# A change to a kernel

A Trainium2 kernel in raw Bass. Each change is traced through the code before it is run; then its result is given, and at the end why.

## The inputs

The reference program's inputs, by name, type and shape:

~~~text
L0_attn_x: float32 [1, 2048, 512]
L0_attn_W_qkv: float32 [512, 1536]
L0_attn_b_qkv: float32 [1536]
L0_attn_W_out: float32 [512, 512]
L0_attn_b_out: float32 [512]
L0_ffn_W1: float32 [2048, 512]
L0_ffn_W2: float32 [512, 2048]
L0_ffn_W3: float32 [2048, 512]
L0_c: float32 [1, 512]
L0_wmod: float32 [512, 3072]
L1_attn_Wq: float32 [512, 512]
L1_attn_bq: float32 [512]
L1_attn_Wk: float32 [512, 512]
L1_attn_bk: float32 [512]
L1_attn_Wv: float32 [512, 512]
L1_attn_bv: float32 [512]
L1_attn_Wo: float32 [512, 512]
L1_attn_bo: float32 [512]
L1_ffn_gate_w: float32 [1408, 512]
L1_ffn_up_w: float32 [1408, 512]
L1_ffn_down_w: float32 [512, 1408]
L1_ffn_gate_s: float32 [1408]
L1_ffn_up_s: float32 [1408]
L1_ffn_down_s: float32 [512]
L1_c: float32 [1, 512]
L1_wmod: float32 [512, 3072]
~~~

## The kernel

This version passes the check below. Parts that the changes do not touch are left out, as marked.

~~~python
from contextlib import ExitStack
import concourse.bass as bass
from concourse import mybir
F32 = mybir.dt.float32
F32R = mybir.dt.float32r
BF16 = mybir.dt.bfloat16
ALU = mybir.AluOpType
ACT = mybir.ActivationFunctionType
AX_X = mybir.AxisListType.X
P = 128
S = 2048
D = 512
HEADS = 16
HD = D // HEADS
G = HEADS // 4
KT = D // P
T = S // P
NB = S // 512
TB = 512 // P
H0 = 2048
H1 = 1408
LN_EPS = 1e-5
# ... lines 23 to 28 stand in the diff
        def sb(ctx, name, shape, dt=F32):
            return ctx.enter_context(nc.sbuf_tensor(name, shape, dt))
        held = {}
        def sem(ctx, name):
            def give_back():
                nc.clear_and_free_semaphores(held.pop(id(ctx)))
                nc.all_engine_barrier()
            if id(ctx) not in held:
                held[id(ctx)] = []
                if ctx is not whole:
                    ctx.callback(give_back)
            held[id(ctx)].append(nc.alloc_semaphore(name))
            return held[id(ctx)][-1]
        def dram(name, shape, dt=F32):
            return nc.dram_tensor(name, shape, dt).ap()
        stored = sem(whole, "output_stored")
        banks = whole.enter_context(nc.psum_tensor("banks", [P, 8, 512], F32))
        bank = [banks[:, i, :] for i in range(8)]
# ... lines 47 to 53 stand in the diff
        tokens_b = sb(whole, "tokens_b", [P, T * D])
        early = sb(whole, "early_weights", [P, KT * D])
        early_loaded = sem(whole, "early_loaded")
        early_square = early[:].rearrange("p (k d) -> p k d", k=KT)
        early_pair = early[:].rearrange("p (m k d) -> p m k d", m=2, k=KT)
        early_gate = sb(whole, "early_gate", [P, D])
        OUT0, FFN0, QUERY1, OUT1, FFN1 = 32, 64, 80, 112, 144
        x = tokens_a
        SA, CA, GA, SB, CB, GB = range(6)
        q_hi, q_lo, k_hi, k_lo = (dram(n, [G, P, S]) for n in ("q_hi", "q_lo", "k_hi", "k_lo"))
        w2_mixed = dram("w2_mixed", [H0, D])
        gates = dram("gates", [2 * 2, D])
        max_dram = dram("max_dram", [2, 2 * 4 * TB, P])
        def tile_rows(ap):
            return ap.rearrange("(t p) d -> p t d", p=P)
        def load_early_projection(sp, w, layer):
            sp.dma_start(early_square, tile_rows(w)).then_inc(early_loaded, 16)
            sp.dma_start(early_gate[:], gates[2 * layer:2 * layer + 1, :].broadcast_to([P, D])).then_inc(early_loaded, 16)
        def load_early_pair(sp, gate_w, up_w):
            for m, w in enumerate((gate_w, up_w)):
                sp.dma_start(early_pair[:, m, :, :], tile_rows(w)[:, :, 0:2 * P]).then_inc(early_loaded, 16)
        class Norm:
            def __init__(self, ctx, tag, src, shift, scale, ht_hi, ht_lo, used=None, zbufs=2):
                self.used = used
                self.src, self.shift, self.scale, self.ht = src, shift, scale, (ht_hi, ht_lo)
                self.stats = sb(ctx, tag + "stats", [P, TB, 6])
                self.mv = sb(ctx, tag + "mv", [P, 2, TB, 2])
                self.ve = sb(ctx, tag + "ve", [P, 2, TB])
                self.std = sb(ctx, tag + "std", [P, 2, TB])
# ... lines 83 to 93 left out
            def cols(self, b):
                at = 512 * (b % 2 if self.used else b)
                return slice(at, at + 512)
# ... lines 97 to 99 left out
            def stats_vector(self, dve, b, halves=(0, 1)):
# ... lines 101 to 107 left out
                nc.vector.tensor_scalar(self.ve[:, q, :], self.mv[:, q, :, 1], LN_EPS, None,
                                        ALU.add).then_inc(self.stats_done, 1)
# ... lines 110 to 134 left out
            def h_scalar(self, act, b):
                def hi(k):
# ... lines 137 to 140 left out
                    nc.scalar.copy(self.ht[0][:, k, self.cols(b)], self.h[:, i % 2, :]).then_inc(self.hi_ready, 1)
                for k in range(KT):
# ... lines 143 to 146 left out
                    nc.scalar.activation(self.h[:, i % 2, :], bank[i % 2][:], ACT.Identity,
                                         bias=self.shift[:, k:k + 1],
                                         scale=self.scale[:, k:k + 1]).then_inc(self.h_ready, 1)
                    if k % 2:
                        hi(k - 1)
            def split_vector(self, dve, b):
                for k in range(KT):
                    i, cols = KT * b + k, self.cols(b)
                    if k % 2:
                        dve.wait_ge(self.h_ready, i + 1)
                        nc.vector.tensor_copy(self.ht[0][:, k, cols], self.h[:, i % 2, :]).then_inc(self.hi_ready, 1)
                    dve.wait_ge(self.hi_ready, i + 1)
                    nc.vector.tensor_tensor(self.ht[1][:, k, cols], self.h[:, i % 2, :],
                                            self.ht[0][:, k, cols], ALU.subtract).then_inc(self.ht_ready, 1)
        HALF = 6
        def product(dst, lhs, rhs, n, first=True, last=True, before=None):
            for i in range(n):
                if before:
                    before(i)
                lh, ll = lhs(i)
                rh, rl = rhs(i)
                nc.tensor.matmul(dst, lh, rh, start=(first and i == 0), stop=False)
                nc.tensor.matmul(dst, lh, rl, start=False, stop=False)
                mm = nc.tensor.matmul(dst, ll, rh, start=False, stop=(last and i == n - 1))
            return mm
        with ExitStack() as ctx:
            x0 = tokens_b[:, :].rearrange("p (t d) -> p t d", t=T)
            v = tokens_a
            w_raw = [v[:, TB * i:TB * i + TB, :] for i in range(2)] + [early_square]
            wmod = [v[:, TB * (2 + i):TB * (3 + i), :] for i in range(2)]
            ht_hi = sb(ctx, "ht_hi", [P, KT, 2 * 512], F32R)
            ht_lo = sb(ctx, "ht_lo", [P, KT, 2 * 512], F32R)
            w_hi = sb(ctx, "qkv_w_hi", [P, 3, KT, D], F32R)
            w_lo = sb(ctx, "qkv_w_lo", [P, 3, KT, D], F32R)
            bias_cols = sb(ctx, "qk_bias", [P, 2 * G])
# ... lines 182 to 188 stand in the diff
            cwide = sb(ctx, "cwide", [P, 2, KT, 32])
            mod_parts = sb(ctx, "mod_parts", [P, 2, D])
            gate_rows = sb(ctx, "gate_rows", [P, 2, 2, D])
            gate_sign = sb(ctx, "gate_sign", [P, D])
            gate_size = sb(ctx, "gate_size", [P, D])
            x_loaded = [sem(ctx, f"x_loaded{b}") for b in range(NB)]
            w_loaded = [sem(ctx, f"w_loaded{i}") for i in range(3)]
            w_chunk_loaded = [sem(ctx, f"w_chunk_loaded{k}") for k in range(KT)]
            bias_loaded = sem(ctx, "bias_loaded")
            c_loaded = sem(ctx, "c_loaded")
            const_loaded = sem(ctx, "const_loaded")
            picks_loaded = sem(ctx, "picks_loaded")
            const_ready = sem(ctx, "const_ready")
            csilu_ready = sem(ctx, "csilu_ready")
            cwide_ready = sem(ctx, "cwide_ready")
            wmod_loaded = [sem(ctx, f"wmod_loaded{i}") for i in range(2)]
            mod_mm = sem(ctx, "mod_mm")
            mod_copied = sem(ctx, "mod_copied")
            mod_sum = sem(ctx, "mod_sum")
            mod_read = sem(ctx, "mod_read")
            gate_step = sem(ctx, "gate_step")
            gates_stored = sem(ctx, "gates_stored")
            w_hi_ready = sem(ctx, "w_hi_ready")
            w_ready = sem(ctx, "w_ready")
            qkv_done = sem(ctx, "qkv_done")
            qk_hi_ready = sem(ctx, "qk_hi_ready")
            qkv_out = sem(ctx, "qkv_out")
            qk_lo_ready = sem(ctx, "qk_lo_ready")
            qk_stored = [sem(ctx, f"qk_stored{i}") for i in range(2)]
            PER = 2 * G + TB
            norm = Norm(ctx, "n1_", lambda b, t: x0[:, TB * b + t, :], mod_cols[:, 0, SA, :],
                        mod_cols[:, 0, CA, :], ht_hi, ht_lo,
                        used=lambda act, b: act.wait_ge(qkv_done, PER * (b - 1)))
            VECTORS = [(l, vec) for l in range(2) for vec in (SA, CA, SB, CB, GA, GB)]
            def block_order(b, item, modulate, hooks):
                for m in range(PER):
                    item(b, m)
                    q = PER * b + m
                    if q < 2 * (len(VECTORS) - 2):
                        modulate(q)
                    if m in hooks and b + 1 < NB:
                        hooks[m](b + 1)
            with nc.Block() as block:
                @block.sync
                def _(sp):
                    xt = tile_rows(a["L0_attn_x"])
                    def load_mod(i):
                        l, vec = VECTORS[i]
                        if i >= 2:
                            sp.wait_ge(mod_mm, i - 1)
                        w = a[("L0_wmod", "L1_wmod")[l]][:, vec * D:(vec + 1) * D]
                        sp.dma_start(wmod[i % 2], tile_rows(w)).then_inc(wmod_loaded[i % 2], 16)
                    def load_x(b):
                        rows = slice(TB * b, TB * b + TB)
                        sp.dma_start(x0[:, rows, :], xt[:, rows, :]).then_inc(x_loaded[b], 16)
                    sp.dma_start(ccol[:, 0, :], a["L0_c"]).then_inc(c_loaded, 16)
                    sp.dma_start(ccol[:, 1, :], a["L1_c"]).then_inc(c_loaded, 16)
# ... lines 246 to 252 stand in the diff
                    sp.dma_start(bias_cols[:], a["qk_bias"]).then_inc(bias_loaded, 16)
                    sp.dma_start(bias_v[:], a["v_bias"].broadcast_to([P, D])).then_inc(bias_loaded, 16)
                    load_x(1)
                    sp.dma_start(w_raw[1], tile_rows(a["w_qkv"][1])).then_inc(w_loaded[1], 16)
                    sp.dma_start(w_raw[2], tile_rows(a["w_qkv"][2])).then_inc(w_loaded[2], 16)
                    load_x(2)
                    load_x(3)
                    for i in range(2, len(VECTORS)):
                        load_mod(i)
                @block.gpsimd
                def _(pool):
                    for e in range(NB * 2 * G):
                        b, m = e // (2 * G), e % (2 * G)
                        hi, lo = ((q_hi, q_lo), (k_hi, k_lo))[m // G]
                        cols = slice(512 * b, 512 * b + 512)
                        pool.wait_ge(qk_hi_ready, e + 1)
                        pool.dma_start(hi[m % G, :, cols], out_hi[:, e % 2, :].bitcast(F32)).then_inc(qk_stored[e % 2], 16)
                        pool.wait_ge(qk_lo_ready, e + 1)
                        pool.dma_start(lo[m % G, :, cols], out_lo[:, e % 2, :].bitcast(F32)).then_inc(qk_stored[e % 2], 16)
                    pool.wait_ge(gate_step, 4 * 4)
                    pool.dma_start(gates.rearrange("(one r) d -> one r d", one=1),
                                   gate_rows[0:1, :, :, :].rearrange("p l g d -> p (l g) d")).then_inc(gates_stored, 16)
                    pool.wait_ge(gates_stored, 16)
                    for i in range(2):
                        pool.wait_ge(qk_stored[i], 32 * NB * G)
                @block.tensor
                def _(pe):
                    def modulate(q):
                        i, second = 2 + q // 2, q % 2
                        (sums if second else products)(i)
                    def products(i):
# ... lines 284 to 289 left out
                        for k in range(KT):
                            mm = nc.tensor.matmul(bank[6][32 * k:32 * k + 32, :], cwide[:, l, k, :],
                                                  wmod[i % 2][:, k, :], start=True, stop=True)
                        mm.then_inc(mod_mm, 1)
                    def sums(i):
# ... lines 295 to 300 left out
                        if vec in (GA, GB):
                            mm = nc.tensor.matmul(bank[7][:], picks[:], mod_parts[:, i % 2, :], start=True, stop=True)
                        else:
                            for k in range(KT):
                                mm = nc.tensor.matmul(bank[7][:, k:k + 1], mod_parts[:, i % 2, P * k:P * k + P],
                                                      picks[:, 0:1], start=True, stop=True)
                        mm.then_inc(mod_sum, 1)
                    def item(b, m):
# ... lines 309 to 318 left out
                        dst = bank[2 + n % 4][:]
                        if m < 2 * G:
                            i, c = m // G, slice(P * (m % G), P * (m % G) + P)
                            mm = product(dst, lambda k: (w_hi[:, i, k, c], w_lo[:, i, k, c]),
                                         lambda k: (ht_hi[:, k, cols], ht_lo[:, k, cols]), KT,
                                         before=chunk_ready if m == 0 else None)
                        else:
                            at = cols.start + P * (m - 2 * G)
                            c = slice(at, at + P)
                            mm = product(dst, lambda k: (ht_hi[:, k, c], ht_lo[:, k, c]),
                                         lambda k: (w_hi[:, 2, k, :], w_lo[:, 2, k, :]), KT)
                        mm.then_inc(qkv_done, 1)
# ... lines 331 to 333 left out
                    pe.wait_ge(const_ready, 1)
# ... lines 335 to 381 left out
                def _(dve):
# ... lines 383 to 386 left out
                    def take_sum(i):
                        l, vec = VECTORS[i]
                        dve.wait_ge(mod_sum, i + 1)
                        if vec not in (GA, GB):
                            nc.vector.tensor_scalar(mod_cols[:, l, vec, :], bank[7][:, 0:KT],
                                                    1.0 if vec in (CA, CB) else 0.0, None,
                                                    ALU.add).then_inc(mod_read, 1)
# ... lines 394 to 402 left out
                        nc.vector.scalar_tensor_tensor(out=gate_rows[:, l, int(vec == GB), :], in0=gate_sign[:],
                                                       scalar=-1.0, in1=gate_size[:], op0=ALU.add,
# ... lines 405 to 407 left out
                    def item(b, m):
                        n = PER * b + m
                        src = bank[2 + n % 4][:]
                        if m < 2 * G:
# ... lines 412 to 417 left out
                            nc.vector.scalar_tensor_tensor(out=out_lo[:, e % 2, :], in0=src,
                                                           scalar=bias_cols[:, m:m + 1], in1=out_hi[:, e % 2, :],
                                                           op0=ALU.add, op1=ALU.subtract).then_inc(qkv_out, 1)
                            dve.wait_ge(qkv_out, n + 1)
                            dve.sem_inc(qk_lo_ready, 1)
                        else:
                            dve.wait_ge(qkv_done, n + 1)
                            if b == 2 and m == 2 * G:
                                dve.wait_ge(mod_mm, len(VECTORS))
                            nc.vector.tensor_tensor(v[:, TB * b + m - 2 * G, :], src, bias_v[:],
                                                    ALU.add).then_inc(qkv_out, 1)
                    def stats(b):
                        dve.wait_ge(x_loaded[b], 16)
                        norm.stats_vector(dve, b)
                    def weights(i):
                        if i == 0:
                            for k in range(KT):
                                dve.wait_ge(w_hi_ready, k + 1)
                                nc.vector.tensor_tensor(w_lo[:, 0, k, :], w_raw[0][:, k, :], w_hi[:, 0, k, :],
                                                        ALU.subtract).then_inc(w_ready, 1)
                            return
                        dve.wait_ge(w_hi_ready, KT + i)
                        nc.vector.tensor_tensor(w_lo[:, i, :, :], w_raw[i], w_hi[:, i, :, :],
                                                ALU.subtract).then_inc(w_ready, 1)
                    dve.wait_ge(csilu_ready, 1)
                    nc.vector.tensor_copy(cwide[:], csilu[:].unsqueeze(3).broadcast_to([P, 2, KT, 32])).then_inc(cwide_ready, 1)
                    dve.wait_ge(x_loaded[0], 16)
                    norm.stats_vector(dve, 0)
                    norm.z_vector(dve, 0)
                    dve.wait_ge(const_loaded, 16)
# ... lines 448 to 455 stand in the diff
                    norm.split_vector(dve, 0)
                    weights(1)
                    weights(2)
                    for b in range(NB):
                        block_order(b, item, modulate, {1: stats, 3: lambda nb: norm.z_vector(dve, nb),
                                                        HALF - 1: lambda nb: norm.split_vector(dve, nb)})
        ctx0 = tokens_b[:, :].rearrange("p (g t) -> p g t", g=G)
        with ExitStack() as ctx:
            v = tokens_a
            QS = 4
            kst = sb(ctx, "kst", [P, 2, 4, S], F32R)
            qst = sb(ctx, "qst", [P, QS, 4, 512], F32R)
            probs = sb(ctx, "probs", [P, 3, 2, 512])
# ... lines 469 to 474 stand in the diff
            o_copy = sb(ctx, "o_copy", [P, 512])
            sum_copy = sb(ctx, "sum_copy", [P, 512])
            FW = 64
            fw = [sb(ctx, f"fw{i}", [P, H0 // P, FW]) for i in range(2)]
            NQ = G * NB
            k_loaded = [[sem(ctx, f"k_loaded{i}_{j}") for j in range(NB)] for i in range(2)]
            q_loaded = [sem(ctx, f"q_loaded{i}") for i in range(QS)]
            max_stored = [sem(ctx, f"max_stored{i}") for i in range(QS)]
            ones_ready = sem(ctx, "ones_ready")
            max_mm = sem(ctx, "max_mm")
            max_read = sem(ctx, "max_read")
            max_chain = sem(ctx, "max_chain")
            rows_ready = sem(ctx, "max_rows_ready")
            rows_stored = sem(ctx, "max_rows_stored")
            score_mm = sem(ctx, "score_mm")
            exp_done = sem(ctx, "exp_done")
            pv_done = sem(ctx, "pv_done")
            copied = sem(ctx, "copied")
            o_copied = sem(ctx, "o_copied")
            rec_done = sem(ctx, "rec_done")
            ctx_done = sem(ctx, "ctx_done")
            fw_loaded = sem(ctx, "fw_loaded")
            fw_step = sem(ctx, "fw_step")
            fw_stored = sem(ctx, "fw_stored")
            def slots_before(n):
                g, j = divmod(n, NB)
                return g * (4 * TB * NB * (NB + 1) // 2 + NB) + 4 * TB * j * (j + 1) // 2 + j
            def pairs_before(n):
                g, j = divmod(n, NB)
                return g * (2 * TB * NB * (NB + 1) // 2) + 2 * TB * j * (j + 1) // 2
            LEAD = 6
            PRELUDE = slots_before(1) + 10
            def schedule():
                done, rested = PRELUDE, set()
                goals = [(pairs_before(n) - LEAD, slots_before(n + 1)) for n in range(1, NQ)]
                turns = [goal - 1 for _, goal in goals]
                for n in range(NQ):
                    for i in range(pairs_before(n + 1) - pairs_before(n)):
                        at = pairs_before(n) + i
                        need = [-(-(goal - done) // max(by - at, 1)) for by, goal in goals if goal > done]
                        now = max([0] + need)
                        for turn in turns:
                            if done < turn < done + now:
                                now = turn - done
                            elif done == turn:
                                now = 1 if turn in rested else 0
                                rested.add(turn)
                        yield n, i, range(done, done + now)
                        done += now
            def slot_of(slot):
                n = max(m for m in range(NQ) if slots_before(m) <= slot)
                return n, slot - slots_before(n)
# ... lines 527 to 532 stand in the diff
                        if n == QS:
                            load_early_projection(sp, a["w_out0"], 0)
                        if n >= QS:
                            sp.wait_ge(score_mm, 2 * pairs_before(n - QS + 1))
                        if g >= 2 and j == 0:
                            sp.wait_ge(score_mm, 2 * pairs_before(NB * (g - 1)))
                        for part, (qs, ks) in enumerate(((q_hi, k_hi), (q_hi, k_lo), (q_lo, k_hi))):
                            rows = slice(HD * part, HD * part + HD)
                            sp.dma_start(qst[rows, n % QS, :, :].bitcast(F32),
                                         qs[g, :, cols].rearrange("(h d) t -> d h t", h=4)).then_inc(q_loaded[n % QS], 16)
                            sp.dma_start(kst[rows, g % 2, :, cols].bitcast(F32),
                                         ks[g, :, cols].rearrange("(h d) t -> d h t", h=4)).then_inc(k_loaded[g % 2][j], 16)
                @block.gpsimd
                def _(pool):
                    w2 = a["w2t"].rearrange("(c p) d -> p c d", p=P)
                    w2m = w2_mixed.rearrange("(c p) d -> p c d", p=P)
                    def butterflies(s):
                        cols = slice(FW * s, FW * s + FW)
                        if s:
                            pool.wait_ge(fw_stored, 16 * s)
                        pool.dma_start(fw[0][:], w2[:, :, cols]).then_inc(fw_loaded, 16)
                        pool.wait_ge(fw_loaded, 16 * (s + 1))
                        for r in range(4):
                            half = 1 << r
                            src = fw[r % 2][:].rearrange("p (a b h) d -> p a b (h d)", b=2, h=half)
                            dst = fw[1 - r % 2][:].rearrange("p (a b h) d -> p a b (h d)", b=2, h=half)
                            nc.gpsimd.tensor_tensor(dst[:, :, 0, :], src[:, :, 0, :], src[:, :, 1, :], ALU.add).then_inc(fw_step, 1)
                            nc.gpsimd.tensor_tensor(dst[:, :, 1, :], src[:, :, 0, :], src[:, :, 1, :], ALU.subtract).then_inc(fw_step, 1)
                            pool.wait_ge(fw_step, 8 * s + 2 * r + 2)
                        pool.dma_start(w2m[:, :, cols], fw[0][:]).then_inc(fw_stored, 16)
                    nc.gpsimd.memset(ones[:], 1.0).then_inc(ones_ready, 1)
                    for g in range(2):
                        for j in range(NB):
                            pool.wait_ge(ones_ready, NB * g + j + 1)
                            nc.gpsimd.memset(kst[BIASROW:BIASROW + 2, g, :, 512 * j:512 * j + 512].bitcast(F32),
                                             1.0).then_inc(ones_ready, 1)
                    for n in range(NQ):
                        pool.wait_ge(rows_ready, n + 1)
                        if n >= QS:
                            pool.wait_ge(score_mm, 2 * pairs_before(n - QS + 1))
                        pool.dma_start(max_dram[n % 2], max_rows[:, n % 2, :].bitcast(F32)).then_inc(rows_stored, 16)
                        pool.wait_ge(rows_stored, 16 * (n + 1))
                        pool.dma_start(qst[BIASROW:BIASROW + 2, n % QS, :, :].bitcast(F32),
                                       max_dram[n % 2].rearrange("(part h t) q -> part h (t q)", part=2, h=4)
                                       ).then_inc(max_stored[n % QS], 16)
                        if 2 <= n < 2 + D // FW:
                            butterflies(n - 2)
                    pool.wait_ge(fw_stored, 16 * (D // FW))
                @block.tensor
                def _(pe):
                    def max_step(n, i):
                        g, j = divmod(n, NB)
                        slot = slots_before(n) + i
                        dst = bank[slot % 3]
                        if i == 0:
                            pe.wait_ge(q_loaded[n % QS], 48 * (n // QS + 1))
                            pe.wait_ge(k_loaded[g % 2][j], 48 * (g // 2 + 1))
                        if slot >= 3:
                            pe.wait_ge(max_read, slot - 2)
                        if i == 4 * TB * (j + 1):
                            pe.wait_ge(max_chain, 4 * n + 4)
                            nc.tensor.transpose(dst[0:2 * 4 * TB, 0:P], neg_parts[:], ident[:]).then_inc(max_mm, 1)
                            return
# ... lines 596 to 610 stand in the diff
                        sp_ = pairs_before(n) + i
                        if i == 0:
                            pe.wait_ge(max_stored[n % QS], 16 * (n // QS + 1))
                            pe.wait_ge(ones_ready, 2 * NB + 1)
                        t = kt - TB * j
                        c0 = min(P * max(t, 0), 2 * P)
                        for u in range(2):
                            h = 2 * pair + u
                            sh = 2 * sp_ + u
                            dst = bank[3 + sh % 3]
                            if sh >= 3:
                                pe.wait_ge(exp_done, sh - 2)
                            mm = nc.tensor.matmul(dst[:, c0:512], kst[0:BIASROW + 2, g % 2, h, P * kt:P * kt + P],
                                                  qst[0:BIASROW + 2, n % QS, h, c0:512], start=True, stop=(t < 0))
                            if t >= 0:
                                mw = 2 * P if t == 3 else P
                                mm = nc.tensor.matmul(dst[:, c0:c0 + mw], ident16[:], mask_keys[:, 2 * P - mw:2 * P],
                                                      start=False, stop=True)
                            mm.then_inc(score_mm, 1)
                    def context(n, i):
                        g, j = divmod(n, NB)
                        kt, pair = divmod(i, 2)
                        sp_ = pairs_before(n) + i
                        if i == 0 and n:
                            pe.wait_ge(copied, 2 * n)
                            pe.wait_ge(o_copied, n)
                        pe.wait_ge(exp_done, 2 * sp_ + 2)
                        c0 = P * max(kt - TB * j, 0)
                        first, last = kt == 0, kt == TB * (j + 1) - 1
# ... lines 640 to 644 left out
                        for u in range(2):
                            h = (2 * pair + u + 2) % 4
                            mm = nc.tensor.matmul(bank[7][HD * h:HD * h + HD, c0:512], ones[:],
                                                  probs[:, sp_ % 3, u, c0:512], start=first, stop=last)
                        mm.then_inc(pv_done, 1)
                    for slot in range(PRELUDE):
                        max_step(*slot_of(slot))
                    late = None
                    for n, i, slots in schedule():
                        first = len(slots) // 2
                        score(n, i)
                        for slot in slots[:first]:
                            max_step(*slot_of(slot))
                        if late:
                            context(*late)
                        for slot in slots[first:]:
                            max_step(*slot_of(slot))
# ... lines 662 to 664 left out
                def _(act):
# ... lines 666 to 671 left out
                    for n in range(NQ):
                        j = n % NB
                        for i in range(pairs_before(n + 1) - pairs_before(n)):
# ... lines 675 to 678 left out
                            for u in range(2):
                                sh = 2 * sp_ + u
                                act.wait_ge(score_mm, sh + 1)
                                nc.scalar.activation(probs[:, sp_ % 3, u, c0:512], bank[3 + sh % 3][:, c0:512],
                                                     ACT.Exp, scale=SCALE).then_inc(exp_done, 1)
                            if i == 0 and n:
                                copies(n - 1)
                    copies(NQ - 1)
                @block.vector
                def _(dve):
                    def max_step(n, i):
                        g, j = divmod(n, NB)
                        slot = slots_before(n) + i
                        if i == 4 * TB * (j + 1):
                            parts = 4 * TB
                            dve.wait_ge(max_read, slot)
                            nc.vector.tensor_reduce(neg_max[:], part_max[:, n % 2, :, 0:j + 1], AX_X, ALU.max,
                                                    negate=True).then_inc(max_chain, 1)
                            dve.wait_ge(max_chain, 4 * n + 1)
                            nc.vector.tensor_copy(neg_hi[:], neg_max[:]).then_inc(max_chain, 1)
                            dve.wait_ge(max_chain, 4 * n + 2)
                            nc.vector.tensor_copy(neg_parts[:, 0:parts], neg_hi[:]).then_inc(max_chain, 1)
                            nc.vector.tensor_tensor(neg_parts[:, parts:2 * parts], neg_max[:], neg_hi[:],
                                                    ALU.subtract).then_inc(max_chain, 1)
                            dve.wait_ge(max_mm, slot + 1)
                            if n >= 2:
                                dve.wait_ge(max_stored[(n - 2) % QS], 16 * ((n - 2) // QS + 1))
                            nc.vector.tensor_copy(max_rows[:, n % 2, :], bank[slot % 3][0:2 * parts, 0:P]).then_inc(max_read, 1)
                            dve.wait_ge(max_read, slot + 1)
                            dve.sem_inc(rows_ready, 1)
                            return
                        ht, c = divmod(i, j + 1)
# ... lines 711 to 716 stand in the diff
                        g, j = divmod(n, NB)
                        c = slice(P * part, P * part + P)
                        if part == 0:
                            dve.wait_ge(copied, 2 * n + 2)
                        nc.vector.reciprocal(sum_copy[:, c], sum_copy[:, c]).then_inc(rec_done, 1)
                        dve.wait_ge(rec_done, 4 * n + part + 1)
                        nc.vector.tensor_tensor(ctx0[:, g, 512 * j + P * part:512 * j + P * part + P],
                                                o_copy[:, c], sum_copy[:, c],
                                                ALU.mult).then_inc(ctx_done, 1)
                    def copy_out(n):
                        dve.wait_ge(pv_done, pairs_before(n + 1))
# ... lines 728 to 733 stand in the diff
                        first = len(slots) // 2
                        for slot in slots[:first]:
                            max_step(*slot_of(slot))
                        if n and i == 0:
                            copy_out(n - 1)
                        for slot in slots[first:]:
                            max_step(*slot_of(slot))
                        if n and 2 <= i < 6:
                            normalise(n - 1, i - 2)
                    copy_out(NQ - 1)
                    for part in range(4):
                        normalise(NQ - 1, part)
        def project_out(ctx, tag, there, next_w, bias, src, src_ready, res_ready):
            raw, gate = early_square, early_gate[:]
            bias_row = sb(ctx, tag + "bias", [P, D])
            w_hi = sb(ctx, tag + "w_hi", [P, KT, D], F32R)
            w_lo = sb(ctx, tag + "w_lo", [P, KT, D], F32R)
            c_hi = sb(ctx, tag + "c_hi", [P, 2, G, 2 * P], F32R)
            c_lo = sb(ctx, tag + "c_lo", [P, 2, G, 2 * P], F32R)
            bias_loaded = sem(ctx, tag + "bias_loaded")
            gated = sem(ctx, tag + "w_gated_s")
            bias_gated = sem(ctx, tag + "bias_gated")
            w_hi_s = sem(ctx, tag + "w_hi_s")
            w_ready = sem(ctx, tag + "w_ready")
            hi_s = sem(ctx, tag + "c_hi_s")
            c_ready = sem(ctx, tag + "c_ready")
            xb_ready = sem(ctx, tag + "xb_ready")
            proj = sem(ctx, tag + "proj")
            x_ready = sem(ctx, tag + "x_ready")
            class Parts:
# ... lines 764 to 786 left out
                def bias_gpsimd(pool):
                    pool.wait_ge(bias_gated, 1)
                    for t in range(T):
                        res_ready(pool, t)
                        nc.gpsimd.tensor_tensor(x[:, t, :], x[:, t, :], bias_row[:], ALU.add).then_inc(xb_ready, 1)
# ... lines 792 to 802 left out
                def tensor(pe, i):
                    pe.wait_ge(c_ready, i + 1)
                    for t in range(2):
# ... lines 806 to 809 left out
                        for g in range(G):
                            if n == 0:
                                pe.wait_ge(w_ready, g + 1)
                            mm = product(bank[2 + n % 4][:], lambda _: (c_hi[:, i % 2, g, c], c_lo[:, i % 2, g, c]),
                                         lambda _: (w_hi[:, g, :], w_lo[:, g, :]), 1, first=(g == 0), last=(g == G - 1))
                        mm.then_inc(proj, 1)
                def add_vector(dve, i):
                    for n in (2 * i, 2 * i + 1):
                        dve.wait_ge(proj, n + 1)
                        dve.wait_ge(xb_ready, n + 1)
                        nc.vector.tensor_tensor(x[:, n, :], bank[2 + n % 4][:], x[:, n, :], ALU.add).then_inc(x_ready, 1)
# ... lines 821 to 873 left out
        def feed_forward(tag, layer, there, gate_w, up_w, down_w, hidden, ht, gate_s=None, up_s=None,
# ... lines 875 to 882 left out
            with ExitStack() as ctx:
                def part(at, outer, inner):
                    return tokens_b[:, at:at + outer * inner].rearrange("p (o i) -> p o i", o=outer)
# ... lines 886 to 926 left out
                with nc.Block() as block:
# ... lines 928 to 960 left out
                    def _(pe):
# ... lines 962 to 969 left out
                        def up(k):
                            s, b = steps[k]
                            cols = slice(512 * b, 512 * b + 512)
                            for c in range(len(segs[s])):
# ... lines 974 to 977 left out
                                for m in range(2):
                                    if s and b == 0 and c == 0:
                                        pe.wait_ge(gu_ready, gu_before(s) + m + 1)
                                    mm = product(bank[2 * (u % 2) + m][:],
                                                 lambda i: (wh[m][:, s % 2, i, wc], wl[m][:, s % 2, i, wc]),
                                                 lambda i: (ht[0][:, i, cols], ht[1][:, i, cols]), KT,
                                                 before=(lambda i: pe.wait_ge(gu_ready, KT * m + i + 1)) if k == c == 0 else None)
                                mm.then_inc(up_mm, 1)
# ... lines 986 to 1012 left out
                    def _(act):
# ... lines 1014 to 1038 left out
                        for k, (s, b) in enumerate(steps):
                            if b == 1 and s + 1 < len(segs):
                                weights(s + 1)
                            for c, ch in enumerate(segs[s]):
# ... lines 1043 to 1046 left out
                                nc.scalar.activation(silu[:, u % 2, :], bank[2 * (u % 2)][:], ACT.Silu,
                                                     scale=1.0 if mixed else gs[:, ch:ch + 1]).then_inc(silu_s, 1)
# ... lines 1049 to 1057 left out
                    def _(dve):
# ... lines 1059 to 1087 left out
                        def add_x(k, tiles=range(TB)):
                            s, b = steps[k]
                            for t in tiles:
# ... lines 1091 to 1095 left out
                                nc.vector.tensor_tensor(xt, bank[4 + n % 3][:], xt, ALU.add).then_inc(x_added, 1)
# ... lines 1097 to 1179 left out
        with ExitStack() as ffn:
# ... lines 1181 to 1184 left out
            with ExitStack() as ctx:
# ... lines 1186 to 1222 left out
                with nc.Block() as block:
                    @block.sync
                    def _(sp):
# ... lines 1226 to 1231 left out
                        sp.dma_start(bd_mask[:], a["const"][:, 6 * P:7 * P]).then_inc(small_loaded, 16)
                        sp.dma_start(head_mask[:], a["const"][:, 7 * P:8 * P].rearrange("p (g e) -> p g e", g=G)).then_inc(small_loaded, 16)
# ... lines 1234 to 1246 left out
                    def _(pe):
                        def kv_step(i):
                            pe.wait_ge(k_ready, i + 1)
                            pe.wait_ge(read5, PER * (i // TB) + G + 2 * (i % TB) + 2)
                            for g in range(G):
                                first = i == 0 and g % 2 == 0
                                mm = nc.tensor.matmul(bank[6 + g // 2][:, (g % 2) * kv_cols:(g % 2 + 1) * kv_cols],
                                                      k_tile[:, i % 2, P * g:P * g + P], v_tile[:, i % 2, g, :],
                                                      start=first, stop=(i == T - 1), skip_group_check=True)
                            mm.then_inc(kv_mm, 1)
                        def item(b, m):
# ... lines 1258 to 1264 left out
                            dst = bank[2 + n % 4][:]
                            if m < G:
                                c = slice(P * m, P * m + P)
                                mm = product(dst, lambda k: (w_hi[:, 0, k, c], w_lo[:, 0, k, c]),
                                             lambda k: (ht_hi[:, k, cols], ht_lo[:, k, cols]), KT,
                                             before=chunk_ready if m == 0 else None)
                            else:
# ... lines 1272 to 1274 left out
                                at = cols.start + P * ((m - G) // 2)
                                c = slice(at, at + P)
                                mm = product(dst, lambda k: (ht_hi[:, k, c], ht_lo[:, k, c]),
                                             lambda k: (w_hi[:, i, k, :], w_lo[:, i, k, :]), KT)
                            mm.then_inc(proj5, 1)
# ... lines 1280 to 1287 left out
                    def _(act):
# ... lines 1289 to 1296 left out
                        def item(b, m):
# ... lines 1298 to 1304 left out
                            elif (m - G) % 2 == 0:
# ... lines 1306 to 1309 left out
                                nc.scalar.activation(k_tile[:, i % 2, :], k_biased[:, i % 2, :], ACT.Relu,
                                                     scale=decay_col[:, i:i + 1]).then_inc(k_ready, 1)
# ... lines 1312 to 1321 left out
                    def _(dve):
# ... lines 1323 to 1327 left out
                        def item(b, m):
# ... lines 1329 to 1341 left out
                            if (m - G) % 2 == 0:
                                if i >= 2:
                                    dve.wait_ge(k_ready, i - 1)
                                nc.vector.tensor_tensor(k_biased[:, i % 2, :], bank[2 + n % 4][:], bk[:],
                                                        ALU.add).then_inc(read5, 1)
                            else:
                                if i >= 2:
                                    dve.wait_ge(kv_mm, i - 1)
                                nc.vector.tensor_tensor(v_tile[:, i % 2, :, 0:P],
                                                        bank[2 + n % 4][:].rearrange("p (g e) -> p g e", g=G),
                                                        bv[:].rearrange("p (g e) -> p g e", g=G),
                                                        ALU.add).then_inc(read5, 1)
# ... lines 1354 to 1371 left out
            with ExitStack() as ctx:
# ... lines 1373 to 1376 left out
                at = qt
# ... lines 1378 to 1385 left out
                out_p = project_out(ctx, "o1_", OUT1, (a["gate_wt"], a["up_wt"]), a["b_out1"],
                                    at, lambda act, b: act.wait_ge(at_ready, G * (b + 1)),
# ... lines 1388 to 1394 left out
                def zb_step(pe, i):
                    b, g = divmod(i, G)
                    dst = use_bank(pe, ("zb", i))
# ... lines 1398 to 1400 left out
                    nc.tensor.matmul(dst, spread[:, b, P * g:P * g + P], z_hi[:], start=True, stop=False)
                    nc.tensor.matmul(dst, spread[:, b, P * g:P * g + P], z_lo[:], start=False, stop=True).then_inc(zb_mm, 1)
# ... lines 1403 to 1412 left out
                def attend(dve, i):
# ... lines 1414 to 1416 left out
                    here = at[:, g, 512 * b:512 * b + 512]
# ... lines 1418 to 1425 left out
                with nc.Block() as block:
# ... lines 1427 to 1454 left out
                    def _(act):
                        def numerator(i):
                            b, g = divmod(i, G)
                            act.wait_ge(num_mm, i + 1)
                            nc.scalar.copy(at[:, g, 512 * b:512 * b + 512], bank_of(("num", i))).then_inc(num_copied, 1)
# ... lines 1460 to 1467 left out
                    def _(dve):
# ... lines 1469 to 1474 left out
                        nc.vector.tensor_scalar(z_sum, bank[7][:], Z_EPS, None, ALU.add).then_inc(z_step, 1)
# ... lines 1476 to 1489 left out
def _constants():
# ... lines 1491 to 1496 left out
    full = np.full((P, P), MASKED, np.float32)
    later_key = np.where(i[:, None] > i[None, :], np.float32(MASKED), np.float32(0))
# ... lines 1499 to 1505 left out
    const = np.concatenate([eye, signs, by_key, by_query, same_head, column.reshape(P, -1), picks], 1)
# ... lines 1507 to 1510 left out
    return const.astype(np.float32), spread, decay
def kernel(**inputs):
# ... lines 1513 to 1515 left out
    const, spread, decay = _constants()
# ... lines 1517 to 1519 left out
    row = lambda m: np.asarray(m).reshape(1, -1)
    arrays = {
# ... lines 1522 to 1536 left out
        "const": const, "spread": spread, "decay_row": decay.reshape(1, S), "decay_col": decay.reshape(T, P).T,
# ... lines 1538 to 1548 left out
~~~

## The check

Each version is built for the chip and then run in the instruction-level simulator with its race detector on. The run must end, and the outputs must be finite and agree with the reference within bounds. A version can fail by a data race, a semaphore race, a deadlock, NaN or inf, wrong values, a read of memory that it has not written, or a refusal by the build. The simulator fills memory that was never written with NaN and refuses most reads of bytes that still belong to an earlier tile. The race detector takes semaphore waits and drains, with what follows from them, as order. Queue order serves between TensorE's matmuls and transposes, except in the row-tile case below; on another engine it does not order a compute instruction's write after an earlier compute instruction's read, whatever the distance. It also counts as data races, when nothing orders them, two engines on one PSUM bank and 32-partition quadrant, reads included; two matmuls from different row tiles of one tiling mode into one bank and quadrant; and two Pool instructions in which different Q7 cores both read or both write the same 16 partitions, the cores being counted from each operand's start partition. A wait on an engine's compute instruction covers its earlier compute instructions. Most reads of SBUF or PSUM bytes last written under another tensor's name are refused, padding included.

## Change 1, to the kernel above

~~~diff
--- before.py
+++ after.py
@@ -23,6 +23,7 @@
 Z_EPS = 1e-6
 SCALE = float(HD) ** -0.5
 MASKED = -32768.0
+LOWEST = -3.0e38
 BIASROW = 3 * HD
 def build_program(nc, a, out):
     with ExitStack() as whole:
@@ -47,7 +48,6 @@
         ident = sb(whole, "ident", [P, P])
         ident16 = sb(whole, "ident16", [P, P], BF16)
         mask_keys = sb(whole, "mask_keys", [P, 2 * P], BF16)
-        mask_queries = sb(whole, "mask_queries", [P, 2 * P], BF16)
         hadamard = sb(whole, "hadamard", [P, P], F32R)
         mod_cols = sb(whole, "mod_cols", [P, 2, 6, KT])
         tokens_a = sb(whole, "tokens_a", [P, T, D])
@@ -182,7 +182,7 @@
             bias_v = sb(ctx, "v_bias", [P, D])
             out_hi = sb(ctx, "qk_out_hi", [P, 2, 512], F32R)
             out_lo = sb(ctx, "qk_out_lo", [P, 2, 512], F32R)
-            stage = sb(ctx, "const_stage", [P, 6 * P])
+            stage = sb(ctx, "const_stage", [P, 4 * P])
             picks = sb(ctx, "picks", [P, P])
             ccol = sb(ctx, "ccol", [P, 2, KT])
             csilu = sb(ctx, "csilu", [P, 2, KT])
@@ -246,7 +246,7 @@
                     load_x(0)
                     load_mod(0)
                     load_mod(1)
-                    sp.dma_start(stage[:], a["const"][:, 0:6 * P]).then_inc(const_loaded, 16)
+                    sp.dma_start(stage[:], a["const"][:, 0:4 * P]).then_inc(const_loaded, 16)
                     sp.dma_start(picks[:], a["const"][:, 8 * P:9 * P]).then_inc(picks_loaded, 16)
                     for k in range(KT):
                         sp.dma_start(w_raw[0][:, k, :], tile_rows(a["w_qkv"][0])[:, k, :]).then_inc(w_chunk_loaded[k], 16)
@@ -448,8 +448,7 @@
                     nc.vector.tensor_copy(ident[:], stage[:, 0:P])
                     nc.vector.tensor_copy(ident16[:], stage[:, 0:P])
                     nc.vector.tensor_copy(hadamard[:], stage[:, P:2 * P])
-                    nc.vector.tensor_copy(mask_keys[:], stage[:, 2 * P:4 * P])
-                    nc.vector.tensor_copy(mask_queries[:], stage[:, 4 * P:6 * P]).then_inc(const_ready, 1)
+                    nc.vector.tensor_copy(mask_keys[:], stage[:, 2 * P:4 * P]).then_inc(const_ready, 1)
                     take_sum(0)
                     take_sum(1)
                     weights(0)
@@ -469,6 +468,10 @@
             ones = sb(ctx, "ones", [P, HD])
             part_max = sb(ctx, "part_max", [P, 2, 4 * TB, NB])
             neg_max = sb(ctx, "neg_max", [P, 4 * TB])
+            later = sb(ctx, "later_keys", [P, 5 * P])
+            masked_scores = sb(ctx, "masked_scores", [P, 2, 512])
+            later_ready = sem(ctx, "later_ready")
+            later_loaded = sem(ctx, "later_loaded")
             neg_hi = sb(ctx, "neg_hi", [P, 4 * TB], F32R)
             neg_parts = sb(ctx, "neg_parts", [P, 2 * 4 * TB])
             max_rows = sb(ctx, "max_rows", [2 * 4 * TB, 2, P], F32R)
@@ -527,6 +530,7 @@
             with nc.Block() as block:
                 @block.sync
                 def _(sp):
+                    sp.dma_start(later[:, 3 * P:5 * P], a["const"][:, 4 * P:6 * P]).then_inc(later_loaded, 16)
                     for n in range(NQ):
                         g, j = divmod(n, NB)
                         cols = slice(512 * j, 512 * j + 512)
@@ -596,15 +600,9 @@
                         ht, c = divmod(i, j + 1)
                         h, t = divmod(ht, TB)
                         wide = 512 if c < j else max(P * (t + 1), 2 * P)
-                        mm = nc.tensor.matmul(dst[:, 0:wide], qst[0:BIASROW, n % QS, h, P * t:P * t + P],
-                                              kst[0:BIASROW, g % 2, h, 512 * c:512 * c + wide],
-                                              start=True, stop=(c < j))
-                        if c == j:
-                            at = P * t
-                            mw = 2 * P if t == 0 else P
-                            mm = nc.tensor.matmul(dst[:, at:at + mw], ident16[:], mask_queries[:, 0:mw],
-                                                  start=False, stop=True)
-                        mm.then_inc(max_mm, 1)
+                        nc.tensor.matmul(dst[:, 0:wide], qst[0:BIASROW, n % QS, h, P * t:P * t + P],
+                                         kst[0:BIASROW, g % 2, h, 512 * c:512 * c + wide],
+                                         start=True, stop=True).then_inc(max_mm, 1)
                     def score(n, i):
                         g, j = divmod(n, NB)
                         kt, pair = divmod(i, 2)
@@ -711,6 +709,15 @@
                         t = ht % TB
                         wide = 512 if c < j else max(P * (t + 1), 2 * P)
                         dve.wait_ge(max_mm, slot + 1)
+                        if c == j:
+                            at = P * (TB - 1 - t)
+                            if slot >= 2:
+                                dve.wait_ge(max_read, slot - 1)
+                            nc.vector.tensor_tensor_reduce(out=masked_scores[:, slot % 2, 0:wide], in0=bank[slot % 3][:, 0:wide],
+                                                           in1=later[:, at:at + wide], scale=1.0, scalar=LOWEST,
+                                                           op0=ALU.add, op1=ALU.max,
+                                                           accum_out=part_max[:, n % 2, ht, c:c + 1]).then_inc(max_read, 1)
+                            return
                         nc.vector.tensor_reduce(part_max[:, n % 2, ht, c:c + 1], bank[slot % 3][:, 0:wide], AX_X,
                                                 ALU.max).then_inc(max_read, 1)
                     def normalise(n, part):
@@ -728,6 +735,9 @@
                         if n:
                             dve.wait_ge(ctx_done, 4 * n)
                         nc.vector.tensor_copy(o_copy[:], bank[6][:]).then_inc(o_copied, 1)
+                    nc.vector.memset(later[:, 0:3 * P], 0.0).then_inc(later_ready, 1)
+                    dve.wait_ge(later_ready, 1)
+                    dve.wait_ge(later_loaded, 16)
                     for slot in range(PRELUDE):
                         max_step(*slot_of(slot))
                     for n, i, slots in schedule():
~~~

### Trace

1. The hunks in order.
   - A new constant `LOWEST = -3.0e38`.
   - The bf16 buffer `mask_queries` goes.
   - `stage` shrinks from 6P to 4P columns, and its DMA now takes const columns 0:4P.
   - The DVE copy into `mask_queries` goes, and `const_ready` moves to the `mask_keys` copy.
   - The attention context gains `later` [P, 640], `masked_scores` [P, 2, 512], and the semaphores `later_ready` and `later_loaded`.
   - SP loads const 4P:6P into `later[:, 384:640]`.
   - PE's `max_step` loses its masking matmul; the single matmul has `stop=True` and increments `max_mm`.
   - DVE's `max_step` gains a fused add and max on diagonal slots, reading `bank[slot % 3]` and `later`, and writing `masked_scores` and `part_max`.
   - DVE gains a memset of `later[:, 0:384]` and two waits before its prelude.

2. First block. Does anything still read `stage` past 512 columns? The printed readers use 0:P, 0:P, P:2P and 2P:4P, all inside the 4P buffer. `dve.wait_ge(const_loaded, 16)` precedes them. PE's `pe.wait_ge(const_ready, 1)` formerly waited on the last of five copies and now waits on the last of four. A wait on an engine's compute instruction covers its earlier compute instructions, so `ident`, `ident16` and `hadamard` remain covered. No printed line names `mask_queries` any longer; lines left out cannot be checked for it.

3. Mask layout. `const` concatenates eye, signs, by_key (2P), by_query (2P), and same_head, which sits at 6P:7P as the `bd_mask` load confirms. Thus 4P:6P is by_query, the same bytes that `stage[:, 4 * P:6 * P]` supplied. The removed matmul multiplied by the identity, so its row was the query partition and its column the key. The bank has queries on partitions too, since `qst` is the stationary operand. The orientation agrees.

4. Column offsets, with `at = P * (TB - 1 - t)`.
   - t=0: at=384, wide=256, `later[384:640]`. This is the first and second by_query blocks at bank columns 0 and 128, as the old `mw = 2 * P` did.
   - t=1: at=256, wide=256, giving 128 zeros then the first block at column 128.
   - t=2: at=128, wide=384, giving 256 zeros then the block at 256.
   - t=3: at=0, wide=512, giving 384 zeros then the block at 384.

   Every case equals the old placement P*t, and the greatest end is 640, the buffer's width.

5. Who writes `later` before its first read? Columns 0:384 come from the DVE memset, with `dve.wait_ge(later_ready, 1)` behind it. Columns 384:640 come from the first DMA on SP, which waits on nothing and raises `later_loaded` to 16. Both waits precede slot 0. The two writes are disjoint. Each semaphore has one increment and one wait, so no other increment can meet the wait. The DMA is issued before every SP wait in this block, hence no cycle arises.

6. Does the early DMA hit bytes still in use by the first context? That context ends with its Block, and its semaphores go through `give_back`, which calls `nc.all_engine_barrier()`. Its outgoing DMAs are waited for by pool through `gates_stored` and `qk_stored`, and its printed loads have consumers that wait for them. The early write meets idle bytes.

7. Semaphore counts on PE. Every slot must give one `max_mm`. An ordinary slot gives one through the matmul, and the transpose slot gives one. The old diagonal slot gave one after its second matmul, and the new one gives one on its only matmul. `start=True` overwrites the columns 0:wide and DVE reads exactly 0:wide, so no stale column enters. Bank reuse keeps `pe.wait_ge(max_read, slot - 2)`: slot 3 waits for 1, meaning slot 0 has been read. PE writing slot 1's bank while DVE reads slot 0's concerns different banks of the three.

8. Reuse of `masked_scores`. Slots 0 and 1 write halves 0 and 1 with no wait. Slot 2 writes half 0 after `max_read >= 1`, so slot 0 is finished. Slot 15 waits for 14, so slots 0 to 13 are finished, including 13, the previous user of half 1. Slot 16 is the n=0 transpose and also increments `max_read` once. For n=1, diagonal slots alternate with c=0 slots; the first diagonal slot, 18, waits for 17, which covers slots 0 to 16. Each awaited value lies below what DVE has itself already issued, so it cannot block itself. The write after write is ordered, and nothing reads the scratch.

9. Reuse of `part_max`. The new instruction writes column c of row ht, which `tensor_reduce` wrote before. The final reduce waits with `dve.wait_ge(max_read, slot)`, covering every partial of this n. For n+2 the same half is overwritten, and the read at n was passed by `dve.wait_ge(max_chain, 4 * n + 1)`. The reduce reads only 0:j+1 and all of these are written: c<j by the plain reduce, c=j by the fused one. This closes on the two waits.

10. Operand legality. `in0` is fp32 in PSUM and `in1` is fp32 in SBUF. The Trainium skill's PSUM page allows a VectorE instruction at most one tensor input from PSUM, and here there is exactly one. The different-quadrant hang needs two SBUF tensor inputs, so it does not apply. The outputs are fp32 in SBUF. All operands start at partition 0 and the shapes agree at [P, wide]. The accumulator output is [P, 1].

11. Values. Add, times scale 1.0, then max from the seed -3.0e38, which is finite in fp32 and below every score. The scalar as the reduction's seed is the ordinary reading of the call, though the Trainium skill does not say how this call treats it. Masked scores sit near -32768, as before. The maximum is per query over allowed keys, and the diagonal key is always allowed. The scoring pass still masks with `mask_keys`, unchanged.

12. Space in the attention context, bytes per partition.
   - Whole: 512 + 256 + 512 + 512 + 192 + 32768 + 32768 + 8192 + 2048 = 77760.
   - Context: `kst` 65536, `qst` 32768, `probs` 12288, `ones` 128, `part_max` 512, `neg_max` 64, `later` 2560, `masked_scores` 4096, `neg_hi` 64, `neg_parts` 128, `max_rows` 1024, the two copies 4096, `fw` 8192, giving 131456.
   - Total: 209216. Against about 208 KiB, this leaves about 3,600 bytes.

   It fits, unless the builder holds a further reserve larger than that. Other contexts lose 512 bytes or more. Two more semaphores stay below the 256 on the core, of which some are reserved, by the printed lists.

13. Weighing. The riskiest new access is the write of `masked_scores` at alternating slots, closed by `dve.wait_ge(max_read, slot - 1)`. The reads of `later` close on `later_ready` and `later_loaded`. Remaining doubt lies in the fused call's seed and accumulator handling and in the narrow space margin. No fault was found in the printed lines, so a pass is forecast.

Verdict before the run: it passes the check (chance of passing: 82 in 100).

### Result

The version passed the check. It also gave the right result on a Trainium2 chip.

## Why change 1 passed

A near version failed with a data race:

~~~text
RaceCondition: Single-core race (core 0)
WRITE(masked_scores) without proper synchronization with prior op WRITE(masked_scores) which is DVE instruction #165, but this WRITE is only synchronized with DVE instructions through #164.
Prior Instruction I-8298 : DVE TENSOR_TENSOR_REDUCE_ADD_MAX wait:S[max_mm]>=1 out=[dt.float32@masked_scores_set:[[512, 128], [1, 256]], dt.float32@part_max_set:[[128, 128], [1, 1]]] in=[dt.float32@banks_set:[[4096, 128], [1, 256]], dt.float32@later_keys_set+384:[[640, 128], [1, 256]], -32768, 1] isa_opcode=174 verify=True op_name=TENSOR_TENSOR_REDUCE_ADD_MAX rd1_en=True subdim=0 shape=CustomDveShape.TTSS imm2=0.0 row=1 perf_max=0 stateful=False 
[cut]
~~~

From that version to this one:

~~~diff
--- before.py
+++ after.py
@@ -24,4 +24,5 @@
 SCALE = float(HD) ** -0.5
 MASKED = -32768.0
+LOWEST = -3.0e38
 BIASROW = 3 * HD
 def build_program(nc, a, out):
@@ -469,5 +470,5 @@
             neg_max = sb(ctx, "neg_max", [P, 4 * TB])
             later = sb(ctx, "later_keys", [P, 5 * P])
-            masked_scores = sb(ctx, "masked_scores", [P, 512])
+            masked_scores = sb(ctx, "masked_scores", [P, 2, 512])
             later_ready = sem(ctx, "later_ready")
             later_loaded = sem(ctx, "later_loaded")
@@ -711,6 +712,8 @@
                         if c == j:
                             at = P * (TB - 1 - t)
-                            nc.vector.tensor_tensor_reduce(out=masked_scores[:, 0:wide], in0=bank[slot % 3][:, 0:wide],
-                                                           in1=later[:, at:at + wide], scale=1.0, scalar=MASKED,
+                            if slot >= 2:
+                                dve.wait_ge(max_read, slot - 1)
+                            nc.vector.tensor_tensor_reduce(out=masked_scores[:, slot % 2, 0:wide], in0=bank[slot % 3][:, 0:wide],
+                                                           in1=later[:, at:at + wide], scale=1.0, scalar=LOWEST,
                                                            op0=ALU.add, op1=ALU.max,
                                                            accum_out=part_max[:, n % 2, ht, c:c + 1]).then_inc(max_read, 1)
~~~

The riskiest place is the scratch output of the new fused instruction. Every diagonal slot writes `masked_scores`, and on DVE the check does not order two writes by queue position alone, without a wait or an explicit drain.

The near version had one [P, 512] buffer and no wait. Its message names WRITE against prior WRITE on `masked_scores`. The prior instruction, DVE #165, has `wait:S[max_mm]>=1`, width 256 and `later_keys_set+384`, which is slot 0 (t=0, at=384). The later write was ordered only through #164; it is cut from the message and is likely slot 1.

Here `slot % 2` puts slot 1 in the other half. Slot 2 returns to half 0 only after `dve.wait_ge(max_read, slot - 1)` has seen 1, the increment of slot 0. Every slot increments `max_read` once, the transpose slot 16 included, so slot 18 waits for 17 and slot 20 for 19, which covers slot 18, the last user of half 0.

The rule, from the message and the check's terms, is that two DVE writes to the same bytes need a wait or an explicit drain between them. The mask data is closed separately by `later_ready` and `later_loaded`, and PSUM reuse by PE's `pe.wait_ge(max_read, slot - 2)`. Nothing printed reads the scratch, so the near fault likely would not change a chip's result; that is not run.

The trace in hindsight. The forecast was right. Step 8 decided it: it followed both halves of `masked_scores` across slots 2, 15 and 18 and closed them on `max_read`, the pair that the near version lost. The recount agrees: slot 16 is the n=0 transpose, the first diagonal slot of n=1 is 18, the four mask offsets hold, and the context totals 209216 bytes, leaving about 3,600 below about 208 KiB. Step 11 guessed that `scalar` seeds the maximum, and step 12 left a builder reserve open. The built version and the right result on the chip settle the space doubt and show that the call works with these operands. Step 2 left unprinted readers of `mask_queries` open; the pass settles them too.

To carry over. When a DVE reduction is replaced by a fused form that also writes a full-width scratch output, treat that output as a buffer with reuse. Rotated or not, wait on the previous user's completion or drain, even if nothing ever reads it, because this check orders no two DVE writes by queue position.
